# A change to a kernel

A Trainium2 kernel in Tile. Each change is traced through the code before it is run; then its result is given, and at the end why.

## The inputs

From the reference program:

~~~python
kernel_name = 'mk_gnn_preln_d4_gnn_r8_f90d67'
~~~

The reference program's inputs, by name, type and shape:

~~~text
x: float32 [6250, 128]
src: int32 [100000]
dst: int32 [100000]
edge_type_32: int32 [100000]
edge_weight1: float32 [100000, 1]
L0_gnn_W_fuse: float32 [128, 256]
L0_gnn_b_fuse: float32 [128]
L0_gnn_W_in: float32 [128, 128]
L0_gnn_b_in: float32 [128]
L0_gnn_complex_weight: float32 [65, 2]
L0_gnn_alpha: float32 []
L0_gnn_gamma: float32 [128]
L0_gnn_beta: float32 [128]
L1_gnn_weight: float32 [8, 128, 128]
L1_gnn_w_comp: float32 [32, 8]
L1_gnn_bias_param: float32 [128]
L2_gnn_W_gat: float32 [128, 128]
L2_gnn_att_src: float32 [8, 16]
L2_gnn_att_dst: float32 [8, 16]
L2_gnn_b_gat: float32 [128]
L2_gnn_W1: float32 [128, 512]
L2_gnn_b1: float32 [512]
L2_gnn_W2: float32 [512, 128]
L2_gnn_b2: float32 [128]
L2_gnn_ln1_g: float32 [128]
L2_gnn_ln1_b: float32 [128]
L2_gnn_ln2_g: float32 [128]
L2_gnn_ln2_b: float32 [128]
~~~

## The kernel

This version passes the check below. Parts that the changes do not touch are left out, as marked.

~~~python
from contextlib import ExitStack
import numpy as np
import concourse.bass as bass
import concourse.tile as tile
from concourse import mybir
from concourse._compat import with_exitstack
from concourse.masks import make_identity
F32 = mybir.dt.float32
I32 = mybir.dt.int32
BF16 = mybir.dt.bfloat16
F16 = mybir.dt.float16
AF = mybir.ActivationFunctionType
OP = mybir.AluOpType
AX = mybir.AxisListType
PSUM = bass.MemoryType.PSUM
DVE = mybir.EngineType.DVE
N = 6250
D = 128
E = 100000
P = 125
W = N // P
EC = E // P
CH = 128
NK = (E + W * (CH - 1)) // CH
NS = NK * CH
SF = 8
PAD = 10
R = 32
B = 8
H = 8
C = D // H
FF = 512
FB = FF // D
NF = D // 2 + 1
D0 = D + 8
SW = D + H
K_STEPS = 10
ALPHA = 0.1
EPS = 1e-5
NEG_SLOPE = 0.2
LOADS = 8
FP = 128
FW = 49
FN = FP * FW
GN = 4
GW = FP // GN
NG = FW * GW
GB = (NG + 127) // 128
RL = 16
GMAX = CH - RL + 1
OVR = 6256
EPAD = 512
HG = FW * GN
HB = 8
EP = 125
LL = 782
LP = 128
HALO = 40
LK = LL + HALO
LT = 16
RW = D + 2 * H
ZROW = LP * LK
DUMMY = LP * LL + HALO
BROWS = LP * (LL + 2)
BIG = 1e30
F32R = mybir.dt.float32r
F8 = mybir.dt.float8e4
# ... lines 68 to 79 stand in the diff
def general(ctx: ExitStack, tc: tile.TileContext, a: dict, out: bass.AP, ident):
    nc = tc.nc
    TT, TS, STT = nc.vector.tensor_tensor, nc.vector.tensor_scalar, nc.vector.scalar_tensor_tensor
    const = ctx.enter_context(tc.tile_pool(name="gconst", bufs=1))
    dram = ctx.enter_context(tc.tile_pool(name="gdram", bufs=1, space=bass.MemoryType.DRAM))
    def row_bcast(src, n, parts=P):
        t = const.tile([parts, n], F32, name=f"row_{src.tensor.name}")
        nc.scalar.dma_start(t, bass.AP(tensor=src.tensor, offset=src.offset, ap=[[0, parts], [1, n]]))
        return t
    def column(src, n, blocks=1):
        t = const.tile([n, blocks], F32, name=f"col_{src.tensor.name}")
        nc.scalar.dma_start(t, bass.AP(tensor=src.tensor, offset=src.offset, ap=[[1, n], [n, blocks]]))
        return t
    def nodes(table):
        return table.rearrange("(w p) d -> p w d", p=P)
    def layer_norm(pool, dst, src):
        m = pool.tile([P, W], F32, name="ln_m")
        v = pool.tile([P, W], F32, name="ln_v")
        sq = pool.tile([P, W, D], F32, name="ln_sq")
        nc.vector.tensor_reduce(m, src, AX.X, OP.add)
        TS(m, m, 1.0 / D, None, op0=OP.mult)
        TT(dst, src, m[:, :, None].to_broadcast([P, W, D]), OP.subtract)
        nc.scalar.activation(sq, dst, AF.Square)
        nc.vector.tensor_reduce(v, sq, AX.X, OP.add)
        nc.scalar.activation(v, v, AF.Sqrt, bias=eps[:P], scale=1.0 / D)
        nc.vector.reciprocal(v, v)
        TT(dst, dst, v[:, :, None].to_broadcast([P, W, D]), OP.mult)
    def ln_relu(pool, dst, src):
        layer_norm(pool, dst, src)
        TS(dst, dst, 0.0, None, op0=OP.max)
    def bc_row(row):
        return row[:, None, :].to_broadcast([P, W, row.shape[-1]])
    def leaky(dst, z):
        STT(dst, z, NEG_SLOPE, z, op0=OP.mult, op1=OP.max)
    class Windows:
        def __getitem__(self, k):
            if k % LOADS == 0:
                _, self.values = nc.values_load_multi_w_load_instructions(
                    chunk_win[0:1, k:min(k + LOADS, NK)], engines=[DVE], min_val=0, max_val=W - 1,
                    skip_runtime_bounds_check_because="it counts at most W - 1 window ends")
            return self.values[k % LOADS]
    def gather(tile_, table, idx, k):
        nc.gpsimd.indirect_dma_start(
            out=tile_, out_offset=None, in_=table,
            in_offset=bass.IndirectOffsetOnAxis(ap=idx[:, k:k + 1], axis=0))
    def one_hot(pool, k, weight=None):
        s = pool.tile([CH, P], F32, name="one_hot")
        if weight is None:
            TS(s, node_iota, dst_loc[:, k:k + 1], None, op0=OP.is_equal)
        else:
            TS(s, node_iota, dst_loc[:, k:k + 1], weight[:, k:k + 1], op0=OP.is_equal, op1=OP.mult)
        return s
    def put_at(acc, win, part, op=OP.add):
        at = acc[:, bass.ds(win, 1), :].rearrange("p o d -> p (o d)")
        TT(at, at, part, op)
    def aggregate(acc, table, idx, width, weight=None, tag=""):
        wins = Windows()
        with tc.tile_pool(name=f"rows{tag}", bufs=12) as rp, tc.tile_pool(name=f"hot{tag}", bufs=6) as hp, \
                tc.tile_pool(name=f"agg_ps{tag}", bufs=6, space=PSUM) as ap:
            for k in range(NK):
                win = wins[k]
                rows = rp.tile([CH, width], F32, name="rows")
                gather(rows, table, idx, k)
                ps = ap.tile([P, width], F32, name="part")
                nc.tensor.matmul(ps, one_hot(hp, k, weight), rows, start=True, stop=True)
                put_at(acc, win, ps)
    def transpose_windows(pp, sp, src, w0, n, name):
        ps = pp.tile([D, n, P], F32, name=f"{name}_ps")
        for i in range(n):
            nc.tensor.transpose(ps[:, i, :], src[:, w0 + i, :], ident[:P, :P])
        t = sp.tile([D, n * P], F32, name=name)
        nc.scalar.copy(t, ps.rearrange("d n p -> d (n p)"))
        return t
    blocks = [(w, min(4, W - w)) for w in range(0, W, 4)]
    x = const.tile([P, W, D], F32, name="x")
    eps = const.tile([128, 1], F32, name="eps")
    nc.vector.memset(eps, EPS)
    node_iota = const.tile([CH, P], F32, name="node_iota")
    nc.gpsimd.iota(node_iota, pattern=[[1, P]], base=0, channel_multiplier=0,
                   allow_small_or_imprecise_dtypes=True)
    dst_loc = const.tile([CH, NK], F32, name="dst_loc")
    norm = const.tile([CH, NK], F32, name="norm")
    src_idx = const.tile([CH, NK], I32, name="src_idx")
    rel_idx = const.tile([CH, NK], I32, name="rel_idx")
    dst_idx = const.tile([CH, NK], I32, name="dst_idx")
    chunk_win = const.tile([1, NK], I32, name="chunk_win")
    chunk_end = const.tile([128, W], F32, name="chunk_end")
    dinv = const.tile([P, W], F32, name="dinv")
    slots = dram.tile([NS, SF], F32, name="slots")
# ... lines 169 to 182 left out
    with tc.tile_pool(name="sort", bufs=1) as sp, tc.tile_pool(name="sort2", bufs=2) as sp2, \
# ... lines 184 to 187 left out
        for key in ("dst", "src", "edge_type_32"):
            raw = sp2.tile([P, EC], I32, name="raw")
            nc.sync.dma_start(raw, a[key].rearrange("(p c) -> p c", c=EC))
            if key == "dst":
                nc.vector.tensor_copy(dst_f, raw)
                nc.vector.tensor_copy(pay[:, :, 1], dst_f)
            elif key == "src":
# ... lines 195 to 200 left out
        nc.sync.dma_start(x, nodes(a["x"]))
# ... lines 202 to 208 left out
        TS(win, dst_f, float(P), None, op0=OP.is_ge)
# ... lines 210 to 224 left out
        before = sp.tile([P, P], F32, name="before")
        nc.gpsimd.memset(before, 1.0)
        nc.gpsimd.affine_select(before, before, pattern=[[1, P]], compare_op=OP.is_gt, fill=0.0,
                                base=0, channel_multiplier=-1)
        row_base = pp.tile([P, W], F32, name="row_base")
        nc.tensor.matmul(row_base, before, total, start=True, stop=True)
        count = pp.tile([128, W], F32, name="count")
        nc.tensor.matmul(count, ones[:, :128], total, start=True, stop=True)
        n_chunk_i = sp.tile([128, W], I32, name="n_chunk_i")
        TS(n_chunk_i, count, float(CH - 1), None, op0=OP.add)
        TS(n_chunk_i, n_chunk_i, 7, None, op0=OP.arith_shift_right)
# ... lines 236 to 241 left out
        TT(base, chunk_end[:P], n_chunk[:P], OP.subtract)
# ... lines 243 to 248 left out
        pos_i = sp.tile([P, EC], I32, name="pos_i")
        nc.vector.tensor_copy(pos_i, pos)
        lane = sp.tile([P, EC], I32, name="lane")
        TS(lane, pos_i, CH - 1, None, op0=OP.bitwise_and)
        TS(pos_i, pos_i, 7, None, op0=OP.arith_shift_right)
        row_i = sp.tile([P, EC], I32, name="row_i")
# ... lines 255 to 261 left out
        with tc.tile_pool(name="prep", bufs=1) as qp, tc.tile_pool(name="prep_ps", bufs=1, space=PSUM) as pq:
            ln_relu(qp, h[:, :, :D], x)
            nc.vector.memset(h[:, :, D:], 1.0)
            nc.sync.dma_start(nodes(table0), h)
# ... lines 266 to 325 left out
    with tc.tile_pool(name="l0b", bufs=1) as bp, tc.tile_pool(name="l0w", bufs=2) as wp:
# ... lines 327 to 330 left out
        TS(dinv, cnt, 1.0, None, op0=OP.add)
# ... lines 332 to 334 left out
        TS(rc, cnt, 1.0, None, op0=OP.max)
# ... lines 336 to 338 left out
        with tc.tile_pool(name="l0ps", bufs=2, space=PSUM) as pp:
# ... lines 340 to 360 left out
            TT(sh, beta, sh, OP.subtract)
# ... lines 362 to 368 left out
    with tc.tile_pool(name="l1", bufs=1) as bp:
        acc = bp.tile([P, W, D], F32, name="acc1")
        with tc.tile_pool(name="l1h", bufs=1) as l1h, tc.tile_pool(name="l1w", bufs=2) as wp, \
# ... lines 372 to 391 left out
        aggregate(acc, table1, rel_idx, D, weight=norm, tag="1")
# ... lines 393 to 396 left out
    with tc.tile_pool(name="l2", bufs=1) as lp:
# ... lines 398 to 404 left out
        rows2 = {key: row_bcast(a[f"L2_gnn_{key}"], D)
                 for key in ("att_src", "att_dst", "b_gat", "b2", "ln1_g", "ln1_b", "ln2_g", "ln2_b")}
        with tc.tile_pool(name="l2a", bufs=1) as l2a:
# ... lines 408 to 413 left out
            with tc.tile_pool(name="l2h", bufs=1) as l2h, tc.tile_pool(name="l2w", bufs=2) as wp, \
# ... lines 415 to 428 left out
                nc.sync.dma_start(nodes(table2), hw)
# ... lines 430 to 441 left out
                nc.sync.dma_start(nodes(table2s), mx)
            wins = Windows()
            with tc.tile_pool(name="mrows", bufs=12) as rp, tc.tile_pool(name="mhot", bufs=6) as hp, \
                    tc.tile_pool(name="mdiag", bufs=3) as dp, tc.tile_pool(name="mps", bufs=3, space=PSUM) as ap:
                for k in range(NK):
                    win = wins[k]
                    rows = rp.tile([CH, H], F32, name="mrow")
                    gather(rows, table2s, src_idx, k)
# ... lines 450 to 460 left out
            TS(mx, mx, shift_c, None, op0=OP.subtract)
# ... lines 462 to 464 left out
            nc.sync.dma_start(nodes(table2d), dm)
            TT(mx, a_s, a_d, OP.add)
            leaky(a_d, mx)
            TT(a_d, a_d, dm[:, :, H:], OP.subtract)
# ... lines 469 to 473 left out
        with tc.tile_pool(name="grows", bufs=12) as rp, tc.tile_pool(name="ghot", bufs=6) as hp, \
                tc.tile_pool(name="gsm", bufs=6) as sp, tc.tile_pool(name="gps", bufs=6, space=PSUM) as ap:
            for k in range(NK):
# ... lines 477 to 479 left out
                gather(ends, table2d, dst_idx, k)
                gather(rows, table2, src_idx, k)
# ... lines 482 to 484 left out
                TT(z, z, ends[:, H:], OP.subtract)
# ... lines 486 to 494 left out
        with tc.tile_pool(name="l2f", bufs=1) as fp, tc.tile_pool(name="l2fw", bufs=2) as wp, \
# ... lines 496 to 524 left out
    with tc.tile_pool(name="l3", bufs=1) as lp:
# ... lines 526 to 533 left out
        nc.sync.dma_start(nodes(table3), acc)
        TS(h, h, ALPHA, None, op0=OP.mult)
        with tc.For_i(0, K_STEPS, 1):
            aggregate(acc, table3, src_idx, D, tag="3")
            for w0 in range(0, W, 10):
# ... lines 539 to 542 left out
                nc.sync.dma_start(nodes(table3)[:, ws], acc[:, ws])
        STT(x.rearrange("p w d -> p (w d)"), xk.rearrange("p w d -> p (w d)"), 0.0,
            x.rearrange("p w d -> p (w d)"), op0=OP.max, op1=OP.add)
        nc.sync.dma_start(nodes(out), x)
# ... lines 547 to 551 left out
        for at, stage in reversed(list(enumerate(stages))):
            if 0 <= turn - at < n:
                stage(turn - at)
def _fast(ctx, tc, a, out, pre):
    nc = tc.nc
    TT, TS, STT = nc.vector.tensor_tensor, nc.vector.tensor_scalar, nc.vector.scalar_tensor_tensor
    ident, eps, deg = pre["ident"], pre["eps"], pre["deg"]
    P, W = FP, FW
    const = ctx.enter_context(tc.tile_pool(name="fconst", bufs=1))
    dram = ctx.enter_context(tc.tile_pool(name="fdram", bufs=1, space=bass.MemoryType.DRAM))
# ... lines 562 to 571 left out
    def nodes(table):
        return table.rearrange("(w p) d -> p w d", p=P)
# ... lines 574 to 598 left out
    def gather(tile_, table, idx, k):
        nc.gpsimd.indirect_dma_start(
            out=tile_, out_offset=None, in_=table,
            in_offset=bass.IndirectOffsetOnAxis(ap=idx[:, k:k + 1], axis=0))
# ... lines 603 to 613 left out
    end_row = const.tile([P, W], I32, name="end_row")
    begin_row = const.tile([P, W], I32, name="begin_row")
    src_e = const.tile([LP, LE], I32, name="src_e")
    same_e = const.tile([LP, LE], F32, name="same_e")
    end_e = const.tile([P, TW], I32, name="end_e")
    carry_e = const.tile([P, TW], I32, name="carry_e")
# ... lines 620 to 624 left out
    x_kept = dram.tile([FN, D], F32, name="x_kept")
    z_at = [dram.tile([FN, D], F32, name=f"z_at{i}") for i in range(2)]
    z_first = dram.tile([FN, D], F32, name="z_first")
    scan3 = dram.tile([LP * LE + 1, D], F32, name="scan3")
    carry3 = dram.tile([LP + 1, D], F32, name="carry3")
    adj = dram.tile([DW, P, W * P], F8, name="adj")
# ... lines 631 to 636 left out
    TS(dinv, deg, 1.0, None, op0=OP.add)
    nc.scalar.activation(dinv, dinv, AF.Sqrt)
    nc.vector.reciprocal(dinv, dinv)
    TS(rc, deg, 1.0, None, op0=OP.max)
# ... lines 641 to 643 left out
    src_l = late.tile([LP, LK], I32, name="lane_src")
    norm_l = late.tile([LP, LK], F32, name="lane_norm")
    rel_l = late.tile([LP, LK], I32, name="rel_l")
    same = late.tile([LP, LK], F32, name="same")
    NT = (LK + LT - 1) // LT
    cut = late.tile([LP, NT, LT + 1], F32, name="cut")
    reach = {step: late.tile([LP, LK], F32, name=f"reach{step}") for step in (1, 2, 4, 8)}
# ... lines 651 to 670 left out
    nc.sync.dma_start(x[:, :full, :], nodes(a["x"][0:full * P, :]))
    nc.sync.dma_start(x[:tail, full, :], a["x"][full * P:N, :])
    with tc.tile_pool(name="csr_k", bufs=1) as sp, tc.tile_pool(name="csr_kps", bufs=2, space=PSUM) as pp2:
# ... lines 674 to 678 left out
        row_i = sp.tile([128, GB], I32, name="p_row")
        nc.vector.tensor_copy(row_i, gstart)
        TS(row_i, row_i, 4, None, op0=OP.arith_shift_right)
        got = sp.tile([128, GB, CH], I32, name="p_got")
        for b in range(GB):
            nc.gpsimd.indirect_dma_start(
                out=got[:, b, :], out_offset=None, in_=overlap,
# ... lines 686 to 689 left out
        flat = got.rearrange("p b c -> p (b c)")
        cols = [128, GB, CH]
        t_i = sp.tile(cols, I32, name="p_ti")
        loc = sp.tile(cols, F32, name="p_loc")
        ok = sp.tile(cols, F32, name="p_ok")
        key = sp.tile(cols, F32, name="p_key")
        fl = lambda t: t.rearrange("p b c -> p (b c)")
        TS(fl(t_i), flat, 13, None, op0=OP.arith_shift_right)
        TT(loc, t_i, first[:, :, None].to_broadcast(cols), OP.subtract)
        TS(fl(ok), fl(loc), 0.0, None, op0=OP.is_ge)
        STT(fl(ok), fl(loc), float(GN), fl(ok), op0=OP.is_lt, op1=OP.mult)
        TS(fl(t_i), flat, 8191, None, op0=OP.bitwise_and)
        TS(fl(t_i), fl(t_i), 7, None, op0=OP.arith_shift_right)
        STT(fl(key), fl(t_i), float(GN), fl(loc), op0=OP.mult, op1=OP.add)
        STT(fl(key), fl(key), 1.0, fl(ok), op0=OP.add, op1=OP.mult)
        TS(fl(key), fl(key), -1.0, None, op0=OP.add)
        TS(fl(t_i), flat, FP - 1, None, op0=OP.bitwise_and)
        nc.vector.tensor_copy(fl(loc), fl(t_i))
        for b0 in range(0, GB, 4):
            n = min(4, GB - b0)
            for t, to in ((key, key_v), (loc, key_s)):
# ... lines 711 to 732 left out
        TS(cw, cw, dft_s, None, op0=OP.mult)
# ... lines 734 to 757 left out
    def chores(sp):
        dst_l = sp.tile([LP, LK], I32, name="lane_dst")
        typ_l = sp.tile([LP, LK], I32, name="lane_typ")
        for t, line, fill in ((dst_l, a["dst"], -1), (src_l, a["src"], 0), (typ_l, a["edge_type_32"], 0),
                              (norm_l, a["edge_weight1"], 0.0)):
# ... lines 763 to 769 left out
        nc.scalar.dma_start(scan3[LP * LE:, :], zero[0:1, :D])
        nc.scalar.dma_start(carry3[0:1, :], zero[0:1, :D])
        dst_e = sp.tile([LP, LE], I32, name="dst_e")
        nc.sync.dma_start(dst_e, a["dst"][E0:].rearrange("(p k) -> p k", k=LE))
        nc.sync.dma_start(src_e, a["src"][E0:].rearrange("(p k) -> p k", k=LE))
# ... lines 775 to 789 left out
        for step, t in reach.items():
            TT(t[:, :LK - step], dst_l[:, step:], dst_l[:, :LK - step], OP.is_equal)
            yield
            TS(t[:, :LK - step], t[:, :LK - step], BIG, -BIG, op0=OP.mult, op1=OP.add)
        has = sp.tile([P, W], F32, name="has")
        TS(has, deg, 0.5, None, op0=OP.is_gt)
        row = sp.tile([P, W], F32, name="row")
        TT(row, pre["ends"], deg, OP.subtract)
        TS(row, row, float(HALO - DUMMY), None, op0=OP.add)
        TT(row, row, has, OP.mult)
        TS(begin_row, row, float(DUMMY), None, op0=OP.add)
# ... lines 801 to 807 left out
        for w0 in range(0, W, 7):
# ... lines 809 to 816 left out
        TS(end_row, row, float(ZROW), None, op0=OP.add)
        yield
        nc.vector.memset(same_e[:, 0:1], 0.0)
        TT(same_e[:, 1:], dst_e[:, 1:], dst_e[:, :LE - 1], OP.is_equal)
        edge = sp.tile([P, LP - 1], F32, name="edge")
        nc.gpsimd.iota(edge, pattern=[[LE, LP - 1]], base=LE, channel_multiplier=0,
                       allow_small_or_imprecise_dtypes=True)
        at = {}
        for key in ("last", "first"):
            t = sp.tile([P, TW], F32, name=f"{key}_e")
            if key == "last":
                TS(t, pre["ends"][:, DW:], -1.0 - E0, None, op0=OP.add)
            else:
                TT(t, pre["ends"][:, DW:], deg[:, DW:], OP.subtract)
                TS(t, t, -float(E0), None, op0=OP.add)
            lane = sp.tile([P, TW], F32, name=f"lane_{key}")
            for w0 in range(0, TW, 5):
                n = min(5, TW - w0)
# ... lines 835 to 838 left out
            at[key] = t, lane
            yield
        t = at["last"][0]
        TS(t, t, -float(LP * LE), None, op0=OP.add)
        TT(t, t, has[:, DW:], OP.mult)
        TS(end_e, t, float(LP * LE), None, op0=OP.add)
        t = at["first"][1]
        TT(t, at["last"][1], t, OP.is_gt)
        TT(carry_e, t, at["last"][1], OP.mult)
# ... lines 848 to 854 left out
    with tc.tile_pool(name="bxs", bufs=1) as bx, tc.tile_pool(name="bps", bufs=2, space=PSUM) as bps, \
# ... lines 856 to 865 left out
        def parted(b):
# ... lines 867 to 871 left out
            TT(r1, h, to[:, :, 0, :], OP.subtract)
            nc.scalar.copy(to[:, :, 1, :], r1)
            TT(to[:, :, 2, :], r1, to[:, :, 1, :], OP.subtract)
# ... lines 875 to 909 left out
        behind = None
        for w in range(W + 1):
            if w < W:
                stag = bst.tile([P, W, P], F8, name="stag")
            if behind is not None:
                ps_d = dps.tile([P, 3 * D], F32, name="dense0")
            for q in range(GW // 4):
# ... lines 917 to 933 left out
                if behind is not None:
                    per = (W + GW // 4 - 1) // (GW // 4)
                    dense(ps_d, behind, range(q * per, min(W, (q + 1) * per)))
                if q % 4 == 3:
                    next(between, None)
            if behind is not None:
                finish(w - 1, ps_d)
            if w < W:
                if w < DW:
                    looped = bst.tile([P, P], F8, name="looped")
                    TT(looped, stag[:, w, :], eye, OP.add, saturate=False)
                    nc.sync.dma_start(adj[w], stag.rearrange("p s d -> p (s d)"))
                    nc.sync.dma_start(adj[w][:, w * P:(w + 1) * P], looped)
                behind = stag
# ... lines 948 to 964 left out
        TT(sh, beta, sh, OP.subtract)
    early.close()
    with tc.tile_pool(name="fl1w", bufs=2) as wp, tc.tile_pool(name="fl1hr", bufs=3) as hp, \
# ... lines 968 to 999 left out
    with tc.tile_pool(name="fl1r", bufs=4) as rp:
        before = None
        for k0 in range(0, LK, LT):
            n = min(LT, LK - k0)
            rows = rp.tile([LP, LT, D], F32, name="rows1")
            for t in range(n):
                k = k0 + t
                gather(rows[:, t, :], table1, rel_l, k)
# ... lines 1008 to 1014 left out
    l2p = l2.enter_context(tc.tile_pool(name="fl2", bufs=1, side="right"))
    hw = l2p.tile([P, W, SW], F32, name="hw")
    a_d = l2p.tile([P, W, H], F32, name="a_d")
    own = l2p.tile([P, W, H], F32, name="own")
# ... lines 1019 to 1025 left out
    for i, key in enumerate(("ln1_g", "ln1_b")):
        nc.scalar.dma_start(ln1[:, i:i + 1], a[f"L2_gnn_{key}"].rearrange("(p o) -> p o", o=1))
    rows2 = {key: row_bcast(a[f"L2_gnn_{key}"], D, pool=l2p)
             for key in ("att_src", "att_dst", "b_gat", "ln2_g", "ln2_b")}
    wg = l2p.tile([D, SW + H], F32, name="wg")
    nc.sync.dma_start(wg[:, :D], a["L2_gnn_W_gat"])
    with tc.tile_pool(name="fl2w", bufs=2) as wp, tc.tile_pool(name="fl2ps", bufs=2, space=PSUM) as pp:
# ... lines 1033 to 1037 left out
        got, ht2 = {}, {}
        def take1(b):
            w0, n = blocks[b]
            got[b] = wp.tile([P, 4, D], F32, name="got1", bufs=4)
            for i in range(n):
                gather(got[b][:, i, :], scan1, end_row, w0 + i)
        def end1(b):
            w0, n = blocks[b]
            g = got[b][:, :n, :]
# ... lines 1047 to 1055 left out
        def rows_2(b):
# ... lines 1057 to 1062 left out
            nc.sync.dma_start(nodes(table2)[:, w0:w0 + n, :], hw[:, w0:w0 + n, :])
# ... lines 1064 to 1072 left out
    with tc.tile_pool(name="fl2d", bufs=1) as l2d, tc.tile_pool(name="fl2r", bufs=4) as rp, \
# ... lines 1074 to 1079 left out
        before = up = None
        for k0 in range(0, LK, LT):
# ... lines 1082 to 1084 left out
            for t in range(n):
                gather(rows[:, t, :SW], table2, src_l, k0 + t)
# ... lines 1087 to 1105 left out
            step = 1
            while step < n:
                far = sp.tile([LP, LT, H], F32, name="far2")
                TT(far[:, :n - step], top[:, step:], reach[step][:, k0:k0 + n - step, None].to_broadcast(
                    [LP, n - step, H]), OP.add)
                TT(top[:, :n - step], top[:, :n - step], far[:, :n - step], OP.max)
                step *= 2
            z = sp.tile([LP, LT, H], F32, name="z2")[:, :n, :]
            TT(z, zt[:, :, 1:n + 1].rearrange("p h t -> p t h"), top, OP.subtract)
# ... lines 1115 to 1119 left out
            if k0:
                less = sp.tile([LP, H], F32, name="less2")
                TS(less, top_before[:, :, LT], cut[:, k0 // LT, 1:2], None, op0=OP.add)
                TT(less, less, top[:, 0, :], OP.subtract)
# ... lines 1124 to 1135 left out
        TT(own, hw[:, :, D:], a_d, OP.add)
        leaky(own, own)
# ... lines 1138 to 1142 left out
    with tc.tile_pool(name="fl2f", bufs=2) as fp, tc.tile_pool(name="fl2fps", bufs=1, space=PSUM) as pp, \
            tc.tile_pool(name="fl2fps2", bufs=2, space=PSUM) as pp2:
        got, fac, h1, ht3, ffs, us, z0 = ({} for _ in range(7))
        shape4 = lambda n: [P, n, H, C]
        def take2(b):
            w0, n = blocks[b]
            got[b] = fp.tile([P, 4, RW], F32, name="got2", bufs=3)
            for i in range(n):
                gather(got[b][:, i, :], scan2, end_row, w0 + i)
        def weigh(b):
            w0, n = blocks[b]
            g, o = got[b][:, :n, :], own[:, w0:w0 + n, :]
            f = fac[b] = fp.tile([P, 2, 4, H], F32, name="fac")[:, :, :n, :]
            top = fp.tile([P, 4, H], F32, name="top")[:, :n, :]
            TT(top, o, g[:, :, SW:], OP.max)
            TT(f[:, 0], g[:, :, SW:], top, OP.subtract)
            TT(f[:, 1], o, top, OP.subtract)
            nc.scalar.activation(f, f, AF.Exp)
            TT(top, g[:, :, D:SW], f[:, 0], OP.mult)
            TT(top, top, f[:, 1], OP.add)
            nc.vector.reciprocal(top, top)
            TT(f, f, top[:, None, :, :].to_broadcast([P, 2, n, H]), OP.mult)
        def attend(b):
            w0, n = blocks[b]
            f = fac[b]
            u = us[b] = fp.tile([P, 4, D], F32, name="u")[:, :n, :]
            v = fp.tile([P, 4, D], F32, name="v")[:, :n, :]
            for dst, src, i in ((u, got[b][:, :n, :D], 0), (v, hw[:, w0:w0 + n, :D], 1)):
                TT(dst.rearrange("p w (h c) -> p w h c", h=H), src.rearrange("p w (h c) -> p w h c", h=H),
                   f[:, i, :, :, None].to_broadcast(shape4(n)), OP.mult)
            TT(u, u, v, OP.add)
            TT(u, u, by_node[:, w0:w0 + n, :], OP.add)
        def norm3(b):
            n = blocks[b][1]
            h1[b] = fp.tile([P, 4, D], F32, name="h1g")[:, :n, :]
            layer_norm(fp, h1[b], us[b], n)
        def inner(b):
            n = blocks[b][1]
            ps = pp.tile([D, 4, P], F32, name="ht3_ps")
            for i in range(n):
                nc.tensor.transpose(ps[:, i, :], h1[b][:, i, :], ident)
            ht = ht3[b] = fp.tile([D, 4 * P], F32, name="ht3")
            nc.scalar.activation(ht[:, :n * P], ps[:, :n, :].rearrange("d n p -> d (n p)"), AF.Identity,
                                 bias=ln1[:, 1:2], scale=ln1[:, 0:1])
            ff = ffs[b] = fp.tile([D, FB, 4 * P], F32, name="ff")
            for f in range(FB):
                ps = pp2.tile([D, 4 * P], F32, name="ff_ps")
                nc.tensor.matmul(ps[:, :n * P], w1[:, f * D:(f + 1) * D], ht[:, :n * P], start=True, stop=True)
                nc.scalar.activation(ff[:, f, :n * P], ps[:, :n * P], AF.Relu, bias=b1[:, f:f + 1])
        def outer(b):
            n = blocks[b][1]
            po = pp2.tile([D, 4 * P], F32, name="fo_ps")
            for f in range(FB):
                nc.tensor.matmul(po[:, :n * P], w2[:, f, :], ffs[b][:, f, :n * P], start=(f == 0), stop=(f == FB - 1))
            ut = fp.tile([D, 4 * P], F32, name="u2t")
            STT(ut[:, :n * P], po[:, :n * P], b2, ht3[b][:, :n * P], op0=OP.add, op1=OP.add)
            us[b] = pp2.tile([P, 4, D], F32, name="u2_ps")[:, :n, :]
            for i in range(n):
                nc.tensor.transpose(us[b][:, i, :], ut[:, i * P:(i + 1) * P], ident)
        def norm4(b):
            w0, n = blocks[b]
            t = fp.tile([P, 4, D], F32, name="n4")[:, :n, :]
            layer_norm(fp, t, us[b], n)
            TT(t, t, bc_row(rows2["ln2_g"], n), OP.mult)
            xb = x[:, w0:w0 + n, :]
            TT(xb, xb, t, OP.add)
            nc.sync.dma_start(nodes(x_kept)[:, w0:w0 + n, :], xb)
        def norm5(b):
            w0, n = blocks[b]
            z0[b] = fp.tile([P, 4, D], F32, name="z0")[:, :n, :]
            layer_norm(fp, z0[b], x[:, w0:w0 + n, :], n, relu=True, scale=dinv[:, w0:w0 + n])
        def part5(b):
            w0, n = blocks[b]
            t = fp.tile([P, 4, D], F32, name="z_hi")[:, :n, :]
            TS(t.bitcast(I32), z0[b].bitcast(I32), -4096, None, op0=OP.bitwise_and)
            nc.scalar.copy(parts[0][:, w0:w0 + n, 0, :], t)
            TT(parts[0][:, w0:w0 + n, 1, :], z0[b], t, OP.subtract)
            nc.sync.dma_start(nodes(z_at[0])[:, w0:w0 + n, :], z0[b])
            t = fp.tile([P, 4, D], F32, name="z_al")[:, :n, :]
            TS(t, z0[b], ALPHA, None, op0=OP.mult)
            nc.sync.dma_start(nodes(z_first)[:, w0:w0 + n, :], t)
        in_turn(NB, take2, weigh, attend, norm3, inner, outer, norm4, norm5, part5)
    l2.close()
    mid.close()
    right.close()
    d9 = const.tile([P, W], F32, name="d9")
    back = const.tile([P, W], F32, name="back3")
    TT(d9, dinv, dinv, OP.mult)
    TS(d9, d9, 1.0 - ALPHA, None, op0=OP.mult)
# ... lines 1232 to 1261 stand in the diff
                    nc.scalar.activation(at["z"][:, i, :], at["z"][:, i, :], AF.Relu,
                                         scale=back[:, w0 + i:w0 + i + 1])
            else:
# ... lines 1265 to 1271 stand in the diff
            m = min(n, full - w0)
# ... lines 1273 to 1295 stand in the diff
        if n % 3 == 2:
            nc.vector.tensor_copy(ar, frm)
        else:
            nc.scalar.copy(ar, frm)
    def product(key, i0, i1):
        step, g, c = key
        if c == 0 and i0 == 0:
            sums[g] = pp.tile([D, GD * P], F32, name="dense3")
        for i in range(i0, i1):
            s = c * GS + i
            for part in range(2):
                nc.tensor.matmul(sums[g], parts[step % 2][:, s, part, :], casts[key][:, i].rearrange("p w c -> p (w c)"),
                                 start=(s == 0 and part == 0), stop=(s == W - 1 and part == 1))
    def evict(g, at):
        at["y"] = yp.tile([D, GD * P], F32, name="y3")
        nc.scalar.copy(at["y"], sums[g])
    def turn_back(at):
        at["sums"] = pt.tile([P, GD, D], F32, name="yt3")
        for i in range(GD):
            nc.tensor.transpose(at["sums"][:, i, :], at["y"][:, i * P:(i + 1) * P], ident)
    def collect(step, k, tiles):
        tiles[k] = rp.tile([LP, LC, D], F32, name="rows3")
        for t in range(LC):
            gather(tiles[k][:, t, :], z_at[step % 2], src_e, k * LC + t)
    def run_on(k, tiles):
        for t in range(LC):
            col = k * LC + t
            if col:
# ... lines 1324 to 1349 stand in the diff
            if c == 6:
                state = {}
# ... lines 1352 to 1369 stand in the diff
    last.close()
@with_exitstack
def gnn4_kernel(ctx: ExitStack, tc: tile.TileContext, a: dict, out: bass.AP):
    nc = tc.nc
    TT, TS, STT = nc.vector.tensor_tensor, nc.vector.tensor_scalar, nc.vector.scalar_tensor_tensor
    const = ctx.enter_context(tc.tile_pool(name="pre", bufs=1))
    dram = ctx.enter_context(tc.tile_pool(name="pre_dram", bufs=1, space=bass.MemoryType.DRAM))
    ident = const.tile([128, 128], F32, name="ident_p")
    make_identity(nc, ident)
    eps = const.tile([128, 1], F32, name="eps_p")
    nc.vector.memset(eps, EPS)
    deg = const.tile([FP, FW], F32, name="deg")
    ends = const.tile([FP, FW], F32, name="ends")
    iota_s = const.tile([CH, FP, 2], BF16, name="iota_s")
    nc.gpsimd.iota(iota_s, pattern=[[1, FP], [0, 2]], base=0, channel_multiplier=0,
                   allow_small_or_imprecise_dtypes=True)
    flag = const.tile([1, 1], I32, name="flag")
    redo = const.tile([1, 1], I32, name="redo")
    packed = dram.tile([E + EPAD], I32, name="packed")
    overlap = dram.tile([OVR, CH], I32, name="overlap")
    starts = dram.tile([NG], F32, name="starts")
    with tc.tile_pool(name="csr", bufs=1) as sp, tc.tile_pool(name="csr2", bufs=4) as sp2, \
            tc.tile_pool(name="csr_ps", bufs=1, space=PSUM) as pp, \
            tc.tile_pool(name="csr_ps2", bufs=2, space=PSUM) as pp2:
        dst_i = sp.tile([EP, EC], I32, name="p_dst")
        src_i = sp.tile([EP, EC], I32, name="p_src")
        next_i = sp.tile([EP, EC], I32, name="p_next")
        line = a["dst"]
        nc.sync.dma_start(dst_i, line.rearrange("(p c) -> p c", c=EC))
        nc.scalar.dma_start(src_i, a["src"].rearrange("(p c) -> p c", c=EC))
        nc.vector.memset(next_i, N)
        nc.sync.dma_start(next_i[:EP - 1], line[1:1 + (EP - 1) * EC].rearrange("(p c) -> p c", c=EC))
        nc.sync.dma_start(next_i[EP - 1:EP, :EC - 1], line[1 + (EP - 1) * EC:E].rearrange("(o c) -> o c", o=1))
        pk = sp.tile([EP, EC], I32, name="p_pk")
        TS(pk, dst_i, 13, None, op0=OP.logical_shift_left)
        TT(pk, pk, src_i, OP.bitwise_or)
        nc.sync.dma_start(packed[0:E].rearrange("(p c) -> p c", c=EC), pk)
        rest = sp.tile([16, EPAD // 16], I32, name="p_rest")
        nc.vector.memset(rest, 8191 << 13)
        nc.scalar.dma_start(packed[E:E + EPAD].rearrange("(p c) -> p c", p=16), rest)
        nc.scalar.dma_start(overlap, bass.AP(tensor=packed.tensor, offset=packed.offset, ap=[[RL, OVR], [1, CH]]))
        fall = sp.tile([EP, EC], F32, name="p_fall")
        TT(fall, dst_i, next_i, OP.is_gt)
        bad = sp.tile([EP, 1], F32, name="p_bad")
        nc.vector.tensor_reduce(bad, fall, AX.X, OP.max)
        part_i = sp.tile([EP, EC], I32, name="p_part")
        hi = sp.tile([EP, EC], BF16, name="p_hi")
        lo = sp.tile([EP, EC], BF16, name="p_lo")
        TS(part_i, dst_i, 7, None, op0=OP.arith_shift_right)
        nc.vector.tensor_copy(hi, part_i)
        TS(part_i, dst_i, FP - 1, None, op0=OP.bitwise_and)
        nc.vector.tensor_copy(lo, part_i)
        cnt_ps = pp.tile([FW, FP], F32, name="hist_ps")
        for c0 in range(0, EC, 16):
            oh = sp2.tile([EP, 8, 64, 2], BF16, name="hist_h")
            ol = sp2.tile([EP, 8, FP, 2], BF16, name="hist_l")
            for hot, keys in ((oh, hi), (ol, lo)):
                shape = list(hot.shape)
                k = keys[:, c0:c0 + 16].rearrange("p (a b) -> p a b", b=2)
                TT(hot, k[:, :, None, :].to_broadcast(shape), iota_s[:EP, None, :shape[2], :].to_broadcast(shape),
                   OP.is_equal)
            for c in range(16):
                nc.tensor.matmul(cnt_ps, oh[:, c // 2, :FW, c % 2], ol[:, c // 2, :, c % 2],
                                 start=(c0 + c == 0), stop=(c0 + c == EC - 1))
        cnt = sp.tile([FW, FP], F32, name="p_cnt")
        nc.vector.tensor_copy(cnt, cnt_ps)
        deg_ps = pp2.tile([FP, FW], F32, name="p_ps")
        nc.tensor.transpose(deg_ps, cnt, ident[:FW, :FW])
        nc.vector.tensor_copy(deg, deg_ps)
        ones = sp.tile([FW, FP], F32, name="p_ones")
        nc.vector.memset(ones, 1.0)
        run = sp.tile([FW, FP], F32, name="p_run")
        nc.vector.tensor_tensor_scan(run, ones, cnt, 0.0, op0=OP.mult, op1=OP.add)
        before = sp.tile([FW, FW], F32, name="p_before")
        nc.gpsimd.memset(before, 1.0)
        nc.gpsimd.affine_select(before, before, pattern=[[1, FW]], compare_op=OP.is_gt, fill=0.0,
                                base=0, channel_multiplier=-1)
        base_ps = pp2.tile([FW, 1], F32, name="p_ps")
        nc.tensor.matmul(base_ps, before, run[:, FP - 1:FP], start=True, stop=True)
        base = sp.tile([FW, 1], F32, name="p_base")
        nc.vector.tensor_copy(base, base_ps)
        end = sp.tile([FW, FP], F32, name="p_end")
        TS(end, run, base, None, op0=OP.add)
# ... lines 1453 to 1460 left out
        TS(gs, gs, base, None, op0=OP.add)
# ... lines 1462 to 1470 left out
        nc.gpsimd.affine_select(least, least, pattern=[[0, 1]], compare_op=OP.is_ge, fill=-1.0,
                                base=-DW, channel_multiplier=1)
# ... lines 1473 to 1483 left out
        TS(flag, worst, 0.5, None, op0=OP.is_lt)
        TS(redo, worst, 0.5, None, op0=OP.is_ge)
# ... lines 1486 to 1510 left out
def build(arrays_in):
# ... lines 1512 to 1515 left out
    for name, v in [*((n, arrays_in[n]) for n in _INS), ("dft", dft), ("dft_scale", scale)]:
        v = np.ascontiguousarray(v)
        arrays[f"in_{name}_dram"] = v
        args[name] = nc.dram_tensor(f"in_{name}_dram", v.shape, mybir.dt.from_np(v.dtype), kind="ExternalInput").ap()
    (shape, dtype), = _OUTS
    out = nc.dram_tensor("out_0_dram", shape, mybir.dt.from_np(np.dtype(dtype)), kind="ExternalOutput").ap()
# ... lines 1522 to 1529 left out
~~~

## The check

Each version is built for the chip and then run in the instruction-level simulator with its race detector on. The run must end, and the outputs must be finite and agree with the reference within bounds. A version can fail by a data race, a semaphore race, a deadlock, NaN or inf, wrong values, a read of memory that it has not written, or a refusal by the build. The simulator fills memory that was never written with NaN and refuses most reads of bytes that still belong to an earlier tile. Tile gives a tile its slot at its first write; tiles of one tag take their slots in the order in which the code first writes them, while other ready work may be reordered; a deadlock over slots is found when the kernel is built.

## Change 1, to the kernel above

~~~diff
--- before.py
+++ after.py
@@ -68,12 +68,11 @@
 MULTI = 15
 GD = 4
 GS = 7
-GL = 14
-DW = 40
+DW = 44
 TW = FW - DW
-LE = 145
+LE = 84
 E0 = E - LP * LE
-LC = 5
+LC = 6
 ENGINES = (mybir.EngineType.PE, mybir.EngineType.DVE, mybir.EngineType.Activation, mybir.EngineType.Pool,
            mybir.EngineType.SP)
 @with_exitstack
@@ -1232,30 +1231,34 @@
     nc.vector.reciprocal(back, dinv)
     parts.append(last.enter_context(tc.tile_pool(name="fl3x1", bufs=1)).tile([P, W, 2, D], F32R, name="xr1"))
     ap, cp, yp, sp, rp, ep = (last.enter_context(tc.tile_pool(name=f"fl3{k}", bufs=n))
-                              for k, n in (("a", 3), ("c", 3), ("y", 2), ("s", 2), ("r", 5), ("e", 2)))
+                              for k, n in (("a", 6), ("c", 3), ("y", 2), ("s", 2), ("r", 5), ("e", 1)))
     pp = last.enter_context(tc.tile_pool(name="fl3ps", bufs=3, space=PSUM))
     pt = last.enter_context(tc.tile_pool(name="fl3pt", bufs=2, space=PSUM))
     plan = []
     def then(time, do, *args):
         plan.append((time, len(plan), do, args))
+    def slot(time):
+        return 3 * -int(-time // 3) + 0.01
     def rows_behind(time, step, w0, n, at):
-        out_at, kind = step == K_STEPS - 1, "t" if n == 3 else ""
-        pool, wide = (ep, 3) if n == 3 else (sp, GD)
+        out_at, kind = step == K_STEPS - 1, "t" if n == TW else ""
+        pool, wide = (ep, TW) if kind else (sp, GD)
         z_to, new = z_at[(step + 1) % 2], parts[(step + 1) % 2][:, w0:w0 + n]
         def fetch():
             at["first"] = pool.tile([P, wide, D], F32, name=f"first3{kind}")
             nc.sync.dma_start(at["first"], nodes(z_first)[:, w0:w0 + n, :])
+        def fetch_kept():
+            at["t"] = at["own"] if kind else pool.tile([P, wide, D], F32, name="split_t")
+            nc.sync.dma_start(at["t"], nodes(x_kept)[:, w0:w0 + n, :])
         def scale():
             z = at["z"] = at["more"] if kind else pool.tile([P, wide, D], F32, name="z3")
             for i in range(n):
                 STT(z[:, i, :], at["sums"][:, i, :], d9[:, w0 + i:w0 + i + 1], at["first"][:, i, :],
                     op0=OP.mult, op1=OP.add)
-            t = at["t"] = at["own"] if kind else pool.tile([P, wide, D], F32, name="split_t")
             if out_at:
-                nc.sync.dma_start(t, nodes(x_kept)[:, w0:w0 + n, :])
                 return
-            TS(t.bitcast(I32), z.bitcast(I32), -4096, None, op0=OP.bitwise_and)
-            TT(new[:, :, 1, :], z, t, OP.subtract)
+            at["t"] = at["own"] if kind else pool.tile([P, wide, D], F32, name="split_t")
+            TS(at["t"].bitcast(I32), z.bitcast(I32), -4096, None, op0=OP.bitwise_and)
+            TT(new[:, :, 1, :], z, at["t"], OP.subtract)
         def keep():
             if out_at:
                 for i in range(n):
@@ -1265,7 +1268,7 @@
                 nc.scalar.copy(new[:, :, 0, :], at["t"])
         def store():
             if not out_at:
-                nc.sync.dma_start(nodes(z_to)[:, w0:w0 + n, :], at["z"])
+                nc.gpsimd.dma_start(nodes(z_to)[:, w0:w0 + n, :], at["z"])
                 return
             xb = at["t"]
             TT(xb, xb, at["z"], OP.add)
@@ -1273,23 +1276,21 @@
             nc.sync.dma_start(nodes(out[0:full * P, :])[:, w0:w0 + m, :], xb[:, :m, :])
             if m < n:
                 nc.sync.dma_start(out[full * P:N, :], xb[:tail, m, :])
-        then(time - 3, fetch)
+        then(time - 6, fetch)
+        if out_at:
+            then(time + 0.1 if kind else time - 1, fetch_kept)
+        time = slot(time)
         then(time, scale)
-        then(time + 0.6, keep)
-        then(time + (1.2 if out_at else 0.5), store)
+        then(time + 2.3, keep)
+        then(slot(time + 2.4) if out_at else time + 2.7, store)
     order = [(g, c) for c0, c1 in ((0, 5), (5, 7)) for g in (0, 1) for c in range(c0, c1)]
     order += [(g, c) for g in range(2, DW // GD) for c in range(7)]
     NP = len(order)
     loads, casts, sums = {}, {}, {}
     def load(key):
         step, g, c = key
-        s0 = c * GS
-        wide = GS if c == 4 else 2 * GS
-        am = ap.tile([P, GD, 2 * GS * P], F8, name="am")
-        nc.sync.dma_start(am[:, :, :wide * P],
-                          adj[g * GD:(g + 1) * GD, :, s0 * P:(s0 + wide) * P].rearrange("w p c -> p w c"))
-        for i in range(wide // GS):
-            loads[step, g, c + i] = am[:, :, i * GS * P:(i + 1) * GS * P]
+        am = loads[key] = ap.tile([P, GD, GS * P], F8, name="am")
+        nc.sync.dma_start(am, adj[g * GD:(g + 1) * GD, :, c * GS * P:(c + 1) * GS * P].rearrange("w p c -> p w c"))
     def cast(key, n):
         ar = casts[key] = cp.tile([P, GS, GD, P], F32R, name="ar")
         frm = loads.pop(key).rearrange("p w (s c) -> p s w c", c=P)
@@ -1324,26 +1325,25 @@
                 prev = tiles[k][:, t - 1, :] if t else tiles[k - 1][:, LC - 1, :]
                 STT(tiles[k][:, t, :], prev, same_e[:, col:col + 1], tiles[k][:, t, :], op0=OP.mult, op1=OP.add)
     def put_down(k, tiles):
-        nc.sync.dma_start(scan3[0:LP * LE].rearrange("(p k) d -> p k d", k=LE)[:, k * LC:(k + 1) * LC, :], tiles[k])
         if (k + 1) * LC == LE:
-            nc.sync.dma_start(carry3[1:LP + 1, :], tiles[k][:, LC - 1, :])
-    def fetch_ends(w0, at):
-        at["got"], at["more"] = (ep.tile([P, 3, D], F32, name=f"{k}3") for k in ("got", "more"))
-        for i in range(3):
-            gather(at["got"][:, i, :], scan3, end_e, w0 - DW + i)
-            gather(at["more"][:, i, :], carry3, carry_e, w0 - DW + i)
-    def fetch_own(step, w0, at):
-        at["own"] = ep.tile([P, 3, D], F32, name="own3")
-        nc.sync.dma_start(at["own"], nodes(z_at[step % 2])[:, w0:w0 + 3, :])
+            nc.gpsimd.dma_start(carry3[1:LP + 1, :], tiles[k][:, LC - 1, :])
+        nc.gpsimd.dma_start(scan3[0:LP * LE].rearrange("(p k) d -> p k d", k=LE)[:, k * LC:(k + 1) * LC, :], tiles[k])
+    def fetch_ends(step, at):
+        at["got"], at["more"], at["own"] = (ep.tile([P, TW, D], F32, name=f"{k}3") for k in ("got", "more", "own"))
+        nc.sync.dma_start(at["own"], nodes(z_at[step % 2])[:, DW:, :])
+        for i in range(TW):
+            gather(at["more"][:, i, :], carry3, carry_e, i)
+        for i in range(TW):
+            gather(at["got"][:, i, :], scan3, end_e, i)
     def add_up(at):
+        TT(at["more"], at["own"], at["more"], OP.add)
         TT(at["got"], at["got"], at["more"], OP.add)
-        TT(at["got"], at["got"], at["own"], OP.add)
         at["sums"] = at["got"]
+    pace, behind = 2.9, 6.2
     for step in range(K_STEPS):
         for at, (g, c) in enumerate(order):
             n, key = step * NP + at, (step, g, c)
-            if c in (0, 2, 4, 5):
-                then(n - 4.8, load, key)
+            then(n - 6.3, load, key)
             then(n - 2, cast, key, n)
             then(n, product, key, 0, 3)
             then(n + 0.45, product, key, 3, GS)
@@ -1352,18 +1352,17 @@
                 then(n + 1, evict, g, state)
                 then(n + 1.4, turn_back, state)
                 rows_behind(n + 1.75, step, g * GD, GD, state)
-        tiles, n = {}, step * NP
+        tiles, n = {}, step * NP + behind
         for k in range(LE // LC):
-            there = n + 1.91 * k + 6.5
-            then(max(there - 8, n + 1.3), collect, step, k, tiles)
+            there = n + pace * (k + 1)
+            then(there - pace, collect, step, k, tiles)
+            there = slot(there + 3)
             then(there, run_on, k, tiles)
-            then(there + 0.8, put_down, k, tiles)
-        for j in range(TW // 3):
-            state, w0, there = {}, DW + 3 * j, n + 65.2 + 2.3 * j
-            then(there - 3.2, fetch_ends, w0, state)
-            then(there - 2.5, fetch_own, step, w0, state)
-            then(there, add_up, state)
-            rows_behind(there + 0.05, step, w0, 3, state)
+            then(max(there + 2, n + pace * (k + 4) - 0.1), put_down, k, tiles)
+        state, there = {}, n + pace * (LE // LC + 3) + 0.5
+        then(there, fetch_ends, step, state)
+        then(slot(there + 5), add_up, state)
+        rows_behind(slot(there + 5), step, DW, TW, state)
     with tc.manual_schedule():
         for _, _, do, args in sorted(plan, key=lambda p: p[:2]):
             do(*args)
~~~

### Trace

1. The hunks in order.
- Constants: `GL` removed, `DW` 40→44, `TW` 9→5, `LE` 145→84, `LC` 5→6; `E0` becomes 100000 − 128·84 = 89248. They size `adj`, `scan3`, `end_e`, `carry_e`, `src_e`, `same_e`.
- Pools: `ap` bufs 3→6, `ep` 2→1. New `slot()`.
- `rows_behind`: tail kind now `n == TW`; the `x_kept` load moves to `fetch_kept`; the `z_to` store moves to gpsimd; new times.
- `load`: one `am` tile per key, issued at `n - 6.3`.
- `put_down` moves to gpsimd; `fetch_own` merges into `fetch_ends`; `add_up` reordered.
- Lane timing by `pace, behind`; one tail block per step.

2. Counts. `DW // GD` = 11 groups, so NP = 14 + 9·7 = 77. `LE // LC` = 14 exactly. TW = 5 differs from GD = 4, so `kind` stays unambiguous. `order` gives g0c0-4 at 0-4, g1c0-4 at 5-9, g0c5,c6 at 10,11, g1c5,c6 at 12,13, then g2 at 14-20, up to g10 at 70-76. `GL` appears in no printed line. With E0 = 89248 and about 16 edges per node, edges into nodes ≥ 44·128 = 5632 start near 90112, above E0; the test behind `flag` is left out.

3. Meaning of plan order. `sorted(plan, key=lambda p: p[:2])` fixes trace order, ties by insertion index. Dependencies follow trace order, so each read must be traced after its producer and before the next overwrite. `slot(t)` = 3·ceil(t/3) + 0.01. Let B = 77·step; B mod 3 is 0, 2, 1, 0, … and step 9 has B = 693 ≡ 0.

4. Dense rows, last group g10, `time` = B + 77.75. For B≡0: `scale` B+78.01, `keep` 80.31, `store` 80.71. B≡2: slot gives B+79.01, keep 81.31, store 81.71. B≡1: B+80.01, keep 82.31, store 82.71.
Are `parts` windows 40-43 read too early in the next step? Window 40, 41 lie in c=5 (35-41), first read at key 10, B+87. Windows 42, 43 are in c=6, B+88. Both come after 82.31. Group 9 (windows 36-39, n=69) finishes at least six earlier. The first product of the next step, B+77, reads windows 0-6, long written.

5. Lane chunks, n = B+6.2. `collect` k is at n + 2.9k: 6.2, 9.1, 12.0, …, 43.9. The first `collect` of the next step is at B+83.2, after the latest dense store at 82.71, a margin of 0.49.
`run_on` k is at slot(B + 12.1 + 2.9k). For B≡0: 15.01, then 15.01 or 18.01 (15.0 sits on a float edge), 18.01, 21.01, …, k=13 at slot(49.8) = 51.01. The sequence never decreases and ties fall in k order, so `tiles[k - 1]` is scanned first.
`put_down` 13 is at max(run_on + 2, 6.2 + 49.3 − 0.1 = 55.4). run_on 13 is at most B+52.01 (B≡2: slot of 49.8+2 = 54.01 − 2), so 55.4.

6. `rows3` slots, bufs 5. Tile k's readers are `put_down` k and `run_on` k+1. Tile k+5 is first written at B + 20.7 + 2.9k. `put_down` k is at most max(12.1+2.9k+3.01+2, 17.7+2.9k) = 17.7+2.9k. `run_on` k+1 is below 18.01+2.9k. Both precede 20.7+2.9k, so the Pool queue, which now carries both `put_down` and `collect`, never waits on a later entry of its own.

7. Tail. `there` = B + 6.2 + 49.3 + 0.5 = B+56.0, so `fetch_ends` follows `put_down` 13 at 55.4. `slot(there + 5)` = slot(B+61): B≡0 gives 63.01; B≡1 gives 62.01; B≡2 gives 61.01, or 64.01 if the float lands above 63. Call it T, where `add_up` runs.
`rows_behind(T)` applies `slot` again. T/3 is just above an integer, so `scale` is at T+3, at most B+67.01, with keep 69.31 and store 69.71. All precede the next `collect` (83.2) and the c=6 product (88). `fetch` is at T−6.
In the last step `fetch_kept` is at T+0.1. It overwrites `at["own"]` after `TT(at["more"], at["own"], at["more"], OP.add)` has read it at T. `scale` writes z into `more` after `got` absorbed it. The sum got + more + own is unchanged. The final store has m = min(5, 48−44) = 4, and `xb[:tail, 4, :]` is window 48.

8. `ep` with bufs 1. `got3`, `more3` and `own3` are last read by B+69.71 and rewritten at B+133. `first3t` is read in `scale` and refetched a step later. No tile waits on a later reader. `own` reads `z_at[step % 2][:, 44:]`, stored in the previous step's tail, or by `part5` for step 0.

9. Overwrites of `z_at`. Step s+1 writes `z_at[s % 2]` from g0 onward, about B+77+15. The readers in step s end at B+56. `scan3` is rewritten from B+77+17.7, after the gathers at B+56. No read crosses a write.

10. `sp` tags, bufs 2. Dense times are n+1.75 for n = 11, 13, 20, …. With B≡0, g0 (12.75) and g1 (14.75) both slot to 15.01. `first3` is fetched at 6.75 and 8.75; g2's fetch is at 15.75, after both scales. With B≡2, g0 is at 13.01 and g1 at 16.01; g2's fetch at 15.75 needs only g0's slot, which is free. B≡1 gives 14.01 and 17.01, the same pattern.
`z3`/`split_t`: g0's are released by 17.71; g2's scale is at about 22-24.
Last step: `fetch_kept` at 11.75, 13.75, then 20.75. g0 and g1 store at slot(17.41) = 18.01, before 20.75. Later groups: g2 scales at 24.01 and stores at 27.01, while g4 fetches at 34.75. Two slots suffice.

11. PSUM `yt3`, bufs 2. `turn_back` runs at 12.4, 14.4, 21.4; g0's reader is at 15.01 or earlier. For g10 the reader is at most 80.01 and the next allocation is at 89.4. `dense3` (bufs 3) timing is unchanged.

12. `am`, bufs 6. Load n is at n−6.3 and its cast at n−2. Load n+6 is at n−0.3, after cast n. `loads.pop(key)` finds every key. `cast` rearranges `[P, GD, 896]` to s=7, matching `ar`.

13. Space per partition. `am` is 6·4·896 = 21504 B, equal to the old 3·4·1792. `ep` falls from 2·4·1536 = 12288 to 4·2560 = 10240. `rows3` rises from 12800 to 15360. Net growth is 512 B, less the shrink of `src_e` and `same_e` (2·61·4 = 488 B), plus small `TW` savings. The total cannot be formed, but growth is near zero.

14. Gpsimd DMAs. These are plain fp32 SBUF→DRAM copies with no cast or transpose, legal on SWDGE per the Trainium skill, "DMA: Bandwidth & Descriptors". That page warns that one queue does not order DMAs; the `scan3` and `z_at` gathers rely on Tile's tracked dependencies on those DRAM tiles. Runs are 128 to 640 descriptors of at least 512 B.

15. Forecast. No fault was found. The riskiest new access is the first `collect` at B+83.2 against g10's `store` at B+82.71, closed by `behind = 6.2`; `fetch_ends` at 56.0 after `put_down` at 55.4 is next. The change is expected to pass, with residual risk in space and left-out lines.

Verdict before the run: it passes the check (chance of passing: 80 in 100).

### Result

The version passed the check. It also gave the right result on a Trainium2 chip.

## Why change 1 passed

A near version deadlocked:

~~~text
DeadlockException: Deadlock detected!
Tile split_t_41702 (needed by I-41703, InstDMACopy from kernel.py::1251) is waiting for a slot of tag 'split_t' (without tag= or offset=, a tile's tag is its name) of pool 'fl3s' (bufs=2); all of that tag's slots are held by split_t_41439, split_t_41479.
If the tiles on a line above must be live at the same time, raise bufs= for their tag or give some of them another tag.
  line 1529, in kernel: nc, arrays = build(inputs)
  line 1524, in build: with tile.TileContext(nc) as tc:
~~~

From that version to this one:

~~~diff
--- before.py
+++ after.py
@@ -1247,7 +1247,7 @@
             at["first"] = pool.tile([P, wide, D], F32, name=f"first3{kind}")
             nc.sync.dma_start(at["first"], nodes(z_first)[:, w0:w0 + n, :])
-            if out_at and not kind:
-                at["t"] = pool.tile([P, wide, D], F32, name="split_t")
-                nc.sync.dma_start(at["t"], nodes(x_kept)[:, w0:w0 + n, :])
+        def fetch_kept():
+            at["t"] = at["own"] if kind else pool.tile([P, wide, D], F32, name="split_t")
+            nc.sync.dma_start(at["t"], nodes(x_kept)[:, w0:w0 + n, :])
         def scale():
             z = at["z"] = at["more"] if kind else pool.tile([P, wide, D], F32, name="z3")
@@ -1255,12 +1255,7 @@
                 STT(z[:, i, :], at["sums"][:, i, :], d9[:, w0 + i:w0 + i + 1], at["first"][:, i, :],
                     op0=OP.mult, op1=OP.add)
-            if kind:
-                at["t"] = at["own"]
-                if out_at:
-                    nc.sync.dma_start(at["t"], nodes(x_kept)[:, w0:w0 + n, :])
             if out_at:
                 return
-            if not kind:
-                at["t"] = pool.tile([P, wide, D], F32, name="split_t")
+            at["t"] = at["own"] if kind else pool.tile([P, wide, D], F32, name="split_t")
             TS(at["t"].bitcast(I32), z.bitcast(I32), -4096, None, op0=OP.bitwise_and)
             TT(new[:, :, 1, :], z, at["t"], OP.subtract)
@@ -1283,4 +1278,6 @@
                 nc.sync.dma_start(out[full * P:N, :], xb[:tail, m, :])
         then(time - 6, fetch)
+        if out_at:
+            then(time + 0.1 if kind else time - 1, fetch_kept)
         time = slot(time)
         then(time, scale)
~~~

The tightest place was the tag `split_t` in pool `fl3s` (bufs=2) in the last step, where the tile holds the `x_kept` rows from their load until `store` has sent them to `out`. The check gives the rule that a tile takes its slot at its first write, in code order within a tag; here a `split_t` tile keeps it until its last reader, the store; the plan is traced under `tc.manual_schedule()`.

With B = 693, g0, g1 and g2 have times B+12.75, 14.75 and 21.75. g0 and g1 both scale at 15.01 and store at `slot(time + 2.4)` = 18.01.

In the near version the load sat in `fetch`, at `time - 6`: 6.75, 8.75, 15.75. The third load wanted a slot at 15.75, while both were held by tiles whose stores come at 18.01. That matches the message: an `InstDMACopy` waiting for a slot of `split_t`, held by `split_t_41439` and `split_t_41479`, likely g0's and g1's. The stores use `nc.sync`, behind that load, which likely closes the cycle. The build found it, so no program was made.

The line `then(time + 0.1 if kind else time - 1, fetch_kept)` moves the loads to 11.75, 13.75 and 20.75, so the third follows the stores at 18.01. `first3` still loads at `time - 6`, which is safe because `scale` frees it at 15.01, before 15.75.

The trace in hindsight. Step 10 decided it: `fetch_kept` at 11.75, 13.75 and 20.75 against stores at 18.01, the very slot count that deadlocked the near version. Steps 5, 7 and 9 closed the DRAM orderings.

The bound in step 5 on `run_on` 13 holds on a recount: B≡0 gives B+51.01, B≡1 gives B+50.01 and B≡2 gives B+52.01.

Step 2 left the test behind `flag` to left-out lines, and step 13 could not form the space total. The pass settles that the space fits; it does not show which path `flag` chose.

To carry over. When a load into a pooled tile is moved earlier or later in a hand-timed plan, list for that tag each first write and each last reader by time. Check that write k+bufs comes after the last reader of tile k, above all where groups are closer together than usual or the last step holds the tile longer.
